# Layer 2 softmax weights double-buffered in PSUM, the carry product moved to SBUF, and the next chunk's max chain scheduled earlier on the vector engine

A Trainium2 kernel in raw Bass, reviewed for correctness before it was run.

## The reference

~~~python
import numpy as np
import jax
import jax.numpy as jnp
def _softmax(x, axis=-1):
    return jax.nn.softmax(x, axis=axis)
def _gelu(x):
    return jax.nn.gelu(x, approximate=True)
def _silu(x):
    return jax.nn.silu(x)
def _sigmoid(x):
    return jax.nn.sigmoid(x)
def _layernorm(x, axis=-1, eps=1e-05):
    m = jnp.mean(x, axis=axis, keepdims=True)
    v = jnp.var(x, axis=axis, keepdims=True)
    return (x - m) / jnp.sqrt(v + eps)
def _scatter_add(tgt, idx, src, axis=0):
    return tgt.at[idx].add(src)
def _segment_sum(src, seg, n):
    return jax.ops.segment_sum(src, seg, n)
kernel_name = 'mk_gnn_resnorm_d4_gnn_r16_d47cf1'
def setup_inputs(seed: int=0):
    np.random.seed(seed)
    _w = jnp.asarray
    def _rec_inputs():
        import jax
        import jax.numpy as jnp
        _gk = jax.random.key(seed)
        x = -0.000202 + 1 * jax.random.normal(jax.random.fold_in(_gk, 1), (6250, 64), jnp.float32)
        _s = jax.random.randint(jax.random.fold_in(_gk, 2), (50000,), 0, 6250, jnp.int32)
        _d = jax.random.randint(jax.random.fold_in(_gk, 3), (50000,), 0, 6250, jnp.int32)
        _loop = jnp.arange(6250, dtype=jnp.int32)
        src = jnp.concatenate([_s, _d, _loop])
        dst = jnp.concatenate([_d, _s, _loop])
        _o = jnp.argsort(dst, stable=True)
        src = src[_o]
        dst = dst[_o]
        edge_type_16 = jax.random.randint(jax.random.fold_in(_gk, 13), (106250,), 0, 16, jnp.int32)
        edge_type_8 = jax.random.randint(jax.random.fold_in(_gk, 14), (106250,), 0, 8, jnp.int32)
        return (x, src, dst, edge_type_16, edge_type_8)
    x, src, dst, edge_type_16, edge_type_8 = _rec_inputs()
    def _L0_gnn_setup():
        import jax, jax.numpy as jnp
        import numpy as np
        N_NODES = 6250
        N_EDGES = 62500
        D_IN = 64
        D_OUT = 64
        N_RELS = 16
        key = jax.random.key(seed)
        k1, k2, k3, k4, k5 = jax.random.split(key, 5)
        feat = jax.random.normal(k1, (N_NODES, D_IN), dtype=jnp.float32)
        weight = jax.random.normal(k2, (N_RELS, D_IN, D_OUT), dtype=jnp.float32) * 0.05
        src = jax.random.randint(k3, (N_EDGES,), 0, N_NODES)
        dst = jax.random.randint(k4, (N_EDGES,), 0, N_NODES)
        etypes = jax.random.randint(k5, (N_EDGES,), 0, N_RELS)
        return {'feat': feat, 'weight': weight, 'src': src, 'dst': dst, 'etypes': etypes}
    _L0_gnn_all = _L0_gnn_setup()
    _L0_gnn_in = {k: v for k, v in _L0_gnn_all.items() if k in ('weight',)}
    del _L0_gnn_all
    def _L1_gnn_setup():
        import jax, jax.numpy as jnp
        import numpy as np
        N_NODES = 3125
        N_EDGES = 50000
        FEAT_DIM = 64
        key = jax.random.key(seed)
        k1, k2, k3 = jax.random.split(key, 3)
        x = jax.random.normal(k1, (N_NODES, FEAT_DIM), dtype=jnp.float32)
        beta = jnp.ones((1,), dtype=jnp.float32)
        row_index = jnp.sort(jax.random.randint(k2, (N_EDGES,), 0, N_NODES, dtype=jnp.int32))
        col_index = jax.random.randint(k3, (N_EDGES,), 0, N_NODES, dtype=jnp.int32)
        return {'x': x, 'beta': beta, 'row_index': row_index, 'col_index': col_index}
    _L1_gnn_all = _L1_gnn_setup()
    _L1_gnn_in = {k: v for k, v in _L1_gnn_all.items() if k in ('beta',)}
    del _L1_gnn_all
    def _L2_gnn_setup():
        import jax, jax.numpy as jnp
        import numpy as np
        N = 3125
        E = 50000
        H = 6
        F_IN = 64
        F_OUT = 64
        NEG_SLOPE = 0.2
        key = jax.random.key(seed)
        k1, k2, k3, k4, k5 = jax.random.split(key, 5)
        x = jax.random.normal(k1, (N, F_IN), jnp.float32)
        edge_idx = jax.random.randint(k2, (2, E), 0, N, dtype=jnp.int64)
        scale = 1.0 / np.sqrt(F_IN)
        W_l = jax.random.normal(k3, (F_IN, H * F_OUT), jnp.float32) * scale
        W_r = jax.random.normal(k4, (F_IN, H * F_OUT), jnp.float32) * scale
        att = jax.random.normal(k5, (H, F_OUT), jnp.float32) * scale
        bias = jnp.zeros((F_OUT,), jnp.float32)
        return {'x': x, 'edge_idx': edge_idx, 'W_l': W_l, 'W_r': W_r, 'att': att, 'bias': bias}
    _L2_gnn_all = _L2_gnn_setup()
    _L2_gnn_in = {k: v for k, v in _L2_gnn_all.items() if k in ('W_l', 'W_r', 'att', 'bias')}
    del _L2_gnn_all
    def _L3_gnn_setup():
        import jax, jax.numpy as jnp
        import numpy as np
        N_NODES = 6250
        N_EDGES = 100000
        IN_FEAT = 64
        OUT_FEAT = 64
        NUM_RELS = 8
        NUM_BASES = 2
        key = jax.random.key(seed)
        k_feat, k_w, k_c, k_lw, k_src, k_dst, k_et = jax.random.split(key, 7)
        feat = jax.random.normal(k_feat, (N_NODES, IN_FEAT), dtype=jnp.float32)
        bound = 1.0 / np.sqrt(IN_FEAT)
        W = jax.random.uniform(k_w, (NUM_BASES, IN_FEAT, OUT_FEAT), dtype=jnp.float32, minval=-bound, maxval=bound)
        coeff = jax.random.normal(k_c, (NUM_RELS, NUM_BASES), dtype=jnp.float32)
        h_bias = jnp.zeros((OUT_FEAT,), dtype=jnp.float32)
        loop_weight = jax.random.normal(k_lw, (IN_FEAT, OUT_FEAT), dtype=jnp.float32) * (1.0 / np.sqrt(IN_FEAT))
        src = jax.random.randint(k_src, (N_EDGES,), 0, N_NODES, dtype=jnp.int32)
        dst = jax.random.randint(k_dst, (N_EDGES,), 0, N_NODES, dtype=jnp.int32)
        etypes = jax.random.randint(k_et, (N_EDGES,), 0, NUM_RELS, dtype=jnp.int32)
        return {'feat': feat, 'W': W, 'coeff': coeff, 'h_bias': h_bias, 'loop_weight': loop_weight, 'src': src, 'dst': dst, 'etypes': etypes}
    _L3_gnn_all = _L3_gnn_setup()
    _L3_gnn_in = {k: v for k, v in _L3_gnn_all.items() if k in ('W', 'coeff', 'h_bias', 'loop_weight')}
    del _L3_gnn_all
    return {'x': x, 'src': src, 'dst': dst, 'edge_type_16': edge_type_16, 'edge_type_8': edge_type_8, 'L0_gnn_weight': _L0_gnn_in['weight'], 'L1_gnn_beta': _L1_gnn_in['beta'], 'L2_gnn_W_l': _L2_gnn_in['W_l'], 'L2_gnn_W_r': _L2_gnn_in['W_r'], 'L2_gnn_att': _L2_gnn_in['att'], 'L2_gnn_bias': _L2_gnn_in['bias'], 'L3_gnn_W': _L3_gnn_in['W'], 'L3_gnn_coeff': _L3_gnn_in['coeff'], 'L3_gnn_h_bias': _L3_gnn_in['h_bias'], 'L3_gnn_loop_weight': _L3_gnn_in['loop_weight']}
def reference(x, src, dst, edge_type_16, edge_type_8, L0_gnn_weight, L1_gnn_beta, L2_gnn_W_l, L2_gnn_W_r, L2_gnn_att, L2_gnn_bias, L3_gnn_W, L3_gnn_coeff, L3_gnn_h_bias, L3_gnn_loop_weight):
    import jax
    import jax.numpy as jnp
    def _L0_gnn_ref(feat, weight, src, dst, etypes):
        import jax, jax.numpy as jnp
        import numpy as np
        N_NODES = 6250
        N_EDGES = 62500
        D_IN = 64
        D_OUT = 64
        N_RELS = 16
        h = feat[src]
        n_rels = weight.shape[0]
        e, d_out = (h.shape[0], weight.shape[2])
        def step(m, rw):
            r, w_r = rw
            mask = jnp.where(etypes == r, 1.0, 0.0).astype(h.dtype)
            m = m + mask[:, None] * (h @ w_r)
            return (m, None)
        m0 = jnp.zeros((e, d_out), dtype=h.dtype)
        m, _ = jax.lax.scan(step, m0, (jnp.arange(n_rels), weight))
        out = jax.ops.segment_sum(m, dst, num_segments=feat.shape[0])
        return out
    def _L1_gnn_ref(x, beta, row_index, col_index):
        import jax, jax.numpy as jnp
        import numpy as np
        N_NODES = 3125
        N_EDGES = 50000
        FEAT_DIM = 64
        N = x.shape[0]
        eps = 1e-08
        xn = x * jax.lax.rsqrt(jnp.sum(x * x, axis=-1, keepdims=True) + eps)
        att = beta[0] * jnp.sum(xn[row_index] * xn[col_index], axis=-1)
        m = jax.ops.segment_max(att, row_index, num_segments=N)
        m = jnp.where(jnp.isfinite(m), m, 0.0)
        e = jnp.exp(att - m[row_index])
        denom = jax.ops.segment_sum(e, row_index, num_segments=N)
        alpha = e / jnp.maximum(denom[row_index], 1e-16)
        out = jax.ops.segment_sum(alpha[:, None] * x[col_index], row_index, num_segments=N)
        return out
    def _L2_gnn_ref(x, edge_idx, W_l, W_r, att, bias):
        import jax, jax.numpy as jnp
        import numpy as np
        N = 3125
        E = 50000
        H = 6
        F_IN = 64
        F_OUT = 64
        NEG_SLOPE = 0.2
        n = x.shape[0]
        loops = jnp.arange(n, dtype=edge_idx.dtype)
        src = jnp.concatenate([edge_idx[0], loops])
        dst = jnp.concatenate([edge_idx[1], loops])
        gl = (x @ W_l).reshape(n, H, F_OUT)
        gr = (x @ W_r).reshape(n, H, F_OUT)
        s = jax.nn.leaky_relu(gl[src] + gr[dst], NEG_SLOPE)
        e = jnp.einsum('ehf,hf->eh', s, att)
        m = jax.ops.segment_max(e, dst, num_segments=n)
        p = jnp.exp(e - m[dst])
        denom = jax.ops.segment_sum(p, dst, num_segments=n)
        alpha = p / (denom[dst] + 1e-16)
        msg = alpha[:, :, None] * gl[src]
        out = jax.ops.segment_sum(msg, dst, num_segments=n)
        out = out.mean(axis=1) + bias
        return jax.nn.selu(out)
    def _L3_gnn_ref(feat, W, coeff, h_bias, loop_weight, src, dst, etypes):
        import jax, jax.numpy as jnp
        import numpy as np
        N_NODES = 6250
        N_EDGES = 100000
        IN_FEAT = 64
        OUT_FEAT = 64
        NUM_RELS = 8
        NUM_BASES = 2
        n_nodes, in_feat = feat.shape
        num_bases = coeff.shape[1]
        out_feat = W.shape[-1]
        msg = coeff[etypes][:, :, None] * feat[src][:, None, :]
        agg = jax.ops.segment_sum(msg, dst, num_segments=n_nodes)
        h = agg.reshape(n_nodes, num_bases * in_feat) @ W.reshape(num_bases * in_feat, out_feat)
        h = h + h_bias
        h = h + feat @ loop_weight
        return h
    edge_index = jnp.stack([src, dst])
    x = _layernorm(x + _L0_gnn_ref(x, L0_gnn_weight, src, dst, edge_type_16), axis=-1)
    x = _layernorm(x + _L1_gnn_ref(x, L1_gnn_beta, src, dst), axis=-1)
    x = _layernorm(x + _L2_gnn_ref(x, edge_index, L2_gnn_W_l, L2_gnn_W_r, L2_gnn_att, L2_gnn_bias), axis=-1)
    x = _layernorm(x + _L3_gnn_ref(x, L3_gnn_W, L3_gnn_coeff, L3_gnn_h_bias, L3_gnn_loop_weight, src, dst, edge_type_8), axis=-1)
    return x
_drawn_inputs = setup_inputs
def setup_inputs(seed=0):
    import zlib
    import numpy as np
    out = dict(_drawn_inputs(seed))
    spreads = {'L2_gnn_bias': (0.0, 0.1), 'L3_gnn_h_bias': (0.0, 0.295)}
    factors = {}
    for name, (base, spread) in spreads.items():
        noise = np.random.default_rng([zlib.crc32(name.encode()), seed]).standard_normal(out[name].shape)
        drawn = base * np.exp(spread * noise) if base else spread * noise
        out[name] = jnp.asarray(drawn.astype(out[name].dtype))
    for name, factor in factors.items():
        out[name] = (out[name] * factor).astype(out[name].dtype)
    return out
~~~

## The kernel before

This version passed the check below.

Parts that the change does not touch are left out, as marked.

~~~python
import math
from contextlib import ExitStack
import concourse.bass as bass
from concourse import mybir
P = 128
D = 64
N = 6250
NL = 49
NN = P * NL
E = 106250
NC = 832
EP = P * NC
CH = 16
NCH = NC // CH
R0 = 16
R3 = 8
NBS = 2
H = 6
HW = H * 65
RW = HW + H
R1 = 65 + D
BIG = 1e30
SKIP = 200000.0
GN = 7
NG = NL // GN
NB = (NN + 511) // 512
HV = 4
NX = 6
N1 = 5
NGR = CH // 4
FR = 5
N0 = 8
RA = 4
LAM, ALP = 1.0507009873554805, 1.6732632423543772
HF = ((1999, 8), (1361, 9), (1733, 7), (1117, 10), (1871, 6), (1553, 9))
TWINS = [(a_, b_) for a_ in range(len(HF)) for b_ in range(a_)]
NPR = len(TWINS)
# ... lines 38 to 59 left out
def build(nc, x, src, dst, et16, et8, w0, beta, wl, wr, att, bias2, w3, coeff, hbias, loopw, out):
# ... lines 61 to 63 left out
    ALU = mybir.AluOpType
    ACT = mybir.ActivationFunctionType
    AX = mybir.AxisListType.X
    def dram(name, shape, dt=F32):
        return nc.dram_tensor(name, shape, dt).ap()
# ... lines 69 to 79 left out
    with ExitStack() as ctx:
        names = ["tu", "m3", "ata", "att", "ao", "ab", "ae", "am", "ap", "ar", "at", "ax", "bad", "edges", "f1", "f2", "fin", "fina", "flag", "fr",
                 "i0", "init", "kn", "lp", "ma", "mp", "mv", "n0", "n1", "n3", "na", "oe", "of", "ofo", "or", "orl", "ot",
                 "outd", "ox", "oz", "p1", "p2", "pbad", "pe", "pf", "pl", "pm", "pmd", "pt", "q1", "q2",
                 "rl", "rowg", "rows", "t2", "to", "tua", "u", "uo", "ut", "uta", "v", "w0in", "wpd", "wpz", "wts",
                 "wv", "wva", "x1", "xdi", "si", "again", "xt", "xta", "xtt", "y0ea", "y0ev", "y0pa", "y0pv", "y0t", "y0x", "sx",
# ... lines 86 to 92 left out
        S = {n: ctx.enter_context(nc.semaphore("k_" + n)) for n in names}
        def sb(name, shape, dt=F32):
            return ctx.enter_context(nc.sbuf_tensor(name, shape, dt))
# ... lines 96 to 101 left out
        X = sb("X", [P, NL, D])
        R = sb("R", [P, NL, D])
# ... lines 104 to 108 left out
        KH = sb("KH", [P, P])
        LOH = sb("LOH", [P, NL])
# ... lines 111 to 123 left out
        WB = sb("WB", [P, D])
        LW = sb("LW", [P, 2, D])
        WLR = sb("WLR", [P, H * D])
        WS = sb("WS", [D, H * D])
# ... lines 128 to 141 left out
        ARENA = 38400
        AR = sb("AR", [P, ARENA])
# ... lines 144 to 154 left out
        PS = [ctx.enter_context(nc.psum_tensor(f"ps{i}", [P, 512], F32)) for i in range(8)]
# ... lines 156 to 171 left out
        AF = AR[:, 0:NC * 2].bitcast(I32)
# ... lines 173 to 193 left out
        HS = arena(20000, len(HF), NC).bitcast(I32)
        HD = arena(20000 + len(HF) * NC, len(HF), NC).bitcast(I32)
# ... lines 196 to 199 left out
        IO = arena(5000, NN).bitcast(I32)
        CN = arena(5000 + NN, NN)
        JJ = arena(5000 + 2 * NN, NN)
        RR = arena(5000 + 3 * NN, NC, 4).bitcast(I32)
# ... lines 204 to 400 left out
        NBUF = 4
        GB = arena(13200, NBUF, CH * D)
# ... lines 403 to 497 left out
        WAB = arena(30300, 2, RA * D)
# ... lines 499 to 502 left out
        YB = ((4, 5), (6, 1))
# ... lines 504 to 737 left out
        def soft1(e, c, i):
            Gv = g1v(c)
            Sv = S1[:, c % 3, :].rearrange("p (j d) -> p j d", j=CH)
            Sp = S1[:, (c - 1) % 3, :].rearrange("p (j d) -> p j d", j=CH)
            pe_ = pf1[:, c % 2, :]
            if i == 7 and c == 0:
                return
# ... lines 745 to 757 left out
            elif i == 6:
                m = v.tensor_tensor(pe_[:, 0:CH], e1, m1, ALU.subtract)
            elif i == 7:
                m = v.scalar_tensor_tensor(out=pe_[:, CH:CH + 1], in0=Sp[:, CH - 1, 65:66], scalar=Bn[:, c * CH:c * CH + 1],
                                           in1=m1[:, 0:1], op0=ALU.add, op1=ALU.subtract)
            else:
# ... lines 764 to 769 left out
        def exp1_a(e, c):
            n_ = CH + 1 if c else CH
            e.wait_ge(S["q1"], q1_at(c) + (8 if c else 7))
            s.activation(pw1[:, c % 2, 0:n_], pf1[:, c % 2, 0:n_], ACT.Exp).then_inc(S["x1"], 1)
            s.activation(pf1[:, c % 2, 0:n_], pf1[:, c % 2, 0:n_], ACT.Exp).then_inc(S["x1"], 1)
        def px1(e, c):
            Gv = g1v(c)
            pe_ = pw1[:, c % 2, 0:CH]
            e.wait_ge(S["x1"], 2 * (c + 1))
            v.tensor_tensor(sum1(c)[:, 0:D, :].rearrange("p d j -> p j d"), Gv[:, :, 0:D],
                            bc(pe_.unsqueeze(2), [P, CH, D]), ALU.mult).then_inc(S["p1"], 1)
            v.tensor_copy(sum1(c)[:, D, :], pe_).then_inc(S["p1"], 1)
        def step1(e, c, i):
            if i == 0:
# ... lines 784 to 790 left out
        KE = arena(15400, P)
        LOE = arena(15600, NL)
# ... lines 793 to 947 left out
                            ALU.mult).then_inc(S["mv"], 1)
            mr = fr[:, aw:aw + heads]
            e.wait_ge(S["rowg"], 16 * L)
            e.wait_ge(S["mv"], (L - 1) * 5 + heads + 2)
            c.then(lambda: v.tensor_tensor(Mx, mr, mc, ALU.max))
            c.hold()
            v.tensor_tensor(w1, mr, Mx, ALU.subtract).then_inc(S["mv"], 1)
            v.tensor_tensor(w2, mc, Mx, ALU.subtract).then_inc(S["mv"], 1)
            frv = fr[:, 0:aw].rearrange("p (h d) -> p h d", h=heads)
            tv = Ts.rearrange("p (h d) -> p h d", h=heads)
            e.wait_ge(S["ma"], 3 * L)
            c.up(v.tensor_tensor(frv, frv, bc(w1.unsqueeze(2), [P, heads, 65]), ALU.mult))
            e.wait_ge(S["mp"], 2 * L)
            c.up(v.tensor_tensor(tv, PS[2][:, 0:aw].rearrange("p (h d) -> p h d", h=heads),
                                 bc(w2.unsqueeze(2), [P, heads, 65]), ALU.mult))
            c.then(lambda: v.tensor_tensor(frv, frv, tv, ALU.add))
            c.hold()
            if L == 2:
                v.tensor_copy(mr, Mx).then_inc(S["fr"], 1)
        def mend_soft_t(e, L, heads, base):
            aw = heads * 65
            fr, dgm, mk, Ts = mend_tiles(heads, base)[0:4]
            e.wait_ge(S["mv"], (L - 1) * 5 + heads)
            for i in range((heads + 2) // 3):
                k_ = min(3, heads - 3 * i)
                m = t.matmul(PS[i][:, 0:k_ * P], ones[:], dgm[:, 3 * i:3 * i + k_, :].rearrange("p a b -> p (a b)"),
                             start=True, stop=True)
            m.then_inc(S["mp"], 1)
            e.wait_ge(S["mv"], (L - 1) * 5 + heads + 2)
            t.matmul(PS[2][:, 0:aw], Cq[:], Ts, start=True, stop=True).then_inc(S["mp"], 1)
        def mend_soft_a(e, L, heads, base):
            fr, dgm, mk, Ts, mseg, mc, Mx, w1, w2 = mend_tiles(heads, base)
            e.wait_ge(S["mv"], (L - 1) * 5 + heads + 1)
            s.activation(mseg, mseg, ACT.Exp).then_inc(S["ma"], 1)
            e.wait_ge(S["mv"], (L - 1) * 5 + heads + 4)
            s.activation(w1, w1, ACT.Exp).then_inc(S["ma"], 1)
            s.activation(w2, w2, ACT.Exp).then_inc(S["ma"], 1)
        def mend_row_g(e, L, st, heads, base, nbuf):
            stored_all(e, L, nbuf)
            gather(mend_tiles(heads, base)[0], st[:], fixg[:], "rowg")
        NG1 = arena(23400, 2, GN * 66)
        den = arena(24400, GN)
        xq = arena(24420, 2, 512)
        rl = arena(25500, 2, 3 * 512)
        eto = arena(28600, 2, 512)
        WP = arena(30000, 2, 3 * P)
        VP = arena(30800, 2, 32)
        K1 = 13
        T1 = S1[:, (NCH - 1) % 3, :].rearrange("p (j d) -> p j d", j=CH)[:, CH - 1, :]
        def nodes1_v(e, q):
            nb = NG1[:, q % 2, :].rearrange("p (l d) -> p l d", l=GN)
            sl = slice(q * GN, (q + 1) * GN)
            c = n1c
            e.wait_ge(S[f"nod_{q % 2}"], 1 * 16 * GN * len(range(q % 2, NG, 2)) + 16 * GN * (q // 2 + 1))
            e.wait_ge(S["ec"], q + 1)
            c.then(lambda: v.copy_predicated(nb[:, :, 0:65], bc(has1[:, sl].unsqueeze(2), [P, GN, 65]),
                                             CP1[:, q, :].rearrange("p (l d) -> p l d", l=GN)))
            c.then(lambda: v.tensor_scalar(den, nb[:, :, D], 1e-16, None, op0=ALU.max))
            c.then(lambda: v.reciprocal(den, den))
            c.then(lambda: v.tensor_tensor(nb[:, :, 0:D], nb[:, :, 0:D], bc(den.unsqueeze(2), [P, GN, D]), ALU.mult))
            c.then(lambda: v.tensor_tensor(nb[:, :, 0:D], nb[:, :, 0:D], X[:, sl, :], ALU.add))
            norm_v(e, c, nb[:, :, 0:D], X[:, sl, :], (S["na"], 2 * NG + q + 1))
        def own_t_t(e, q):
            e.wait_ge(S["n1"], K1 * (q + 1))
            if q >= 2:
                e.wait_ge(S["ox"], 2 * (q - 1))
            for l, w, i in pairs_of(q * GN, GN):
                m = t.transpose(PS[q % 2][0:w * D, i * P:(i + 1) * P], xv[:, l * D:(l + w) * D], ident[:])
            m.then_inc(S["ot"], 1)
        def own_t_a(e, q):
            e.wait_ge(S["ot"], q + 1)
            e.wait_ge(S["wpz"], 6)
            if q >= 2:
                e.wait_ge(S["oe"], 2 * q - 2)
            for rows, lo, hi in ((P, 0, 3 * P), (D, 3 * P, 4 * P)):
                s.copy(xq[0:rows, q % 2, lo:hi], PS[q % 2][0:rows, lo:hi]).then_inc(S["ox"], 1)
        def own_z_t(e, u):
            q, hf = divmod(u, 2)
            w_ = (4 - hf) * P
            e.wait_ge(S["ox"], 2 * (q + 1))
            e.wait_ge(S["wpd"], 64)
            for ch in range(3):
                if 3 * u + ch >= 4:
                    e.wait_ge(S["orl"], 3 * u + ch - 3)
                t.matmul(PS[2 + (3 * u + ch) % 4][:, 0:w_], WP[:, hf, ch * P:(ch + 1) * P], xq[:, q % 2, 0:w_],
                         start=True, stop=True).then_inc(S["oz"], 1)
        def own_z_a(e, u):
            w_ = (4 - u % 2) * P
            if u >= 2:
                e.wait_ge(S["oe"], u - 1)
            for ch in range(3):
                e.wait_ge(S["oz"], 3 * u + ch + 1)
                s.activation(rl[:, u % 2, ch * 512:ch * 512 + w_], PS[2 + (3 * u + ch) % 4][:, 0:w_],
                             ACT.Relu).then_inc(S["orl"], 1)
        def own_e_t(e, u):
            q, hf = divmod(u, 2)
            n = 4 - hf
            w_ = n * P
            e.wait_ge(S["orl"], 3 * u + 3)
            if u:
                e.wait_ge(S["ofo"], u)
            for ch in range(3):
                t.matmul(PS[6][32 * ch:32 * ch + 32, 0:w_], A8[:, ch, :], rl[:, u % 2, ch * 512:ch * 512 + w_],
                         start=True, stop=True)
            t.matmul(PS[6][96:128, 0:w_], VP[:, hf, :], xq[:, q % 2, 0:w_], start=True, stop=True).then_inc(S["oe"], 1)
            e.wait_ge(S["ofo"], u + 1)
            if u:
                e.wait_ge(S["or"], u)
            for i in range(n):
                m = t.transpose(PS[7][:, i * P:(i + 1) * P], eto[:, u % 2, i * P:(i + 1) * P], ident[:])
            m.then_inc(S["of"], 1)
        def own_e_a(e, u):
            w_ = (4 - u % 2) * P
            e.wait_ge(S["oe"], u + 1)
            if u >= 2:
                e.wait_ge(S["of"], u - 1)
            s.copy(eto[:, u % 2, 0:w_], PS[6][:, 0:w_]).then_inc(S["ofo"], 1)
        def own_r_v(e, u):
            q, hf = divmod(u, 2)
            n = 4 - hf
            view = PS[7][:, 0:n * P].rearrange("p (i t x) -> p i x t", i=n, t=4)[:, :, 0:H, :]
            cols = slice(q * GN + hf, q * GN + hf + 2 * n - 1, 2)
            e.wait_ge(S["of"], u + 1)
            v.reduce_sum(es[:, cols, :], view, AX).then_inc(S["or"], 1)
        XS = arena(0, NX, CH * P)
        xi2 = arena(12300, P)
        S2 = arena(13312, 2, CH * RW)
        XT2 = arena(25984, 6, 512)
        RL2 = arena(29056, 5, 3 * 512)
        eb = arena(36736, H, CH)
        mf2 = arena(36832, H, CH)
        mb2 = arena(36928, H, CH)
        Bb = arena(37024, H * CH + 1)
        Bf = Bb[:, 0:H * CH].rearrange("p (h j) -> p h j", h=H)
        pf2 = arena(37216, 2, H * (CH + 1))
        pw2 = PS[5][:, 0:H * (CH + 1)]
        tmp2 = PS[5][:, 112:112 + HW].rearrange("p (h d) -> p h d", h=H)
        ETs = arena(37810, 512)
        logits = PS[7][:].rearrange("p (i q x) -> p x q i", i=4, q=4)[:, 0:H]
        B2 = 4 * CH * P
        T2 = S2[:, (NCH - 1) % 2, :].rearrange("p (j d) -> p j d", j=CH)[:, CH - 1, :]
        def xsv(c):
            return XS[:, c % NX, :].rearrange("p (j d) -> p j d", j=CH)
        def s2v(c):
            return S2[:, c % 2, :].rearrange("p (j d) -> p j d", j=CH)
        def p2v(c):
            return pf2[:, c % 2, 0:H * CH].rearrange("p (h j) -> p h j", h=H)
        def q2_at(c):
            return 6 * c - 2 if c else 0
        def p2_end(c):
            return 9 * c + 8
        def g2_chunk(e, c, general):
            for j in range(CH):
                if c >= NX and j % 2 == 0:
                    e.wait_ge(S["p2"], p2_end(c - NX) - 7 + j // 2)
                    e.wait_ge(S["ap"], 33 * (c - NX) + 1 + 2 * (j + 2))
                sem = f"g_{2 * (c % NX) + j // 8}"
                gather(xsv(c)[:, j, :], xt2, Si[:, c * CH + j:c * CH + j + 1], "to" if general else sem)
            if general:
                e.wait_ge(S["to"], 16 * CH * (NCH + c + 1))
                for j in range(CH):
                    gather(xsv(c)[:, j, D:P], xd, Dd[:, c * CH + j:c * CH + j + 1], f"g_{2 * (c % NX) + j // 8}")
        def fill2(e, c, j):
            cur, prv = xsv(c), xsv(c - 1)
            if j % 8 == 0:
                k = 2 * (c % NX) + j // 8
                e.wait_ge(S[f"g_{k}"], gathered_before(2, k) + 8 * CH * (c // NX + 1))
            if c == 0 and j == 0:
                e.wait_ge(S["xdi"], 32)
                v.tensor_copy(cur[:, 0, D:P], xi2[:, 0:D]).then_inc(S["f2"], 1)
                return
            e.wait_ge(S["f2"], 16 * c + j)
            v.copy_predicated(cur[:, j, D:P], bc(gi[:, c * CH + j:c * CH + j + 1], [P, D]),
                              cur[:, j - 1, D:P] if j else prv[:, CH - 1, D:P]).then_inc(S["f2"], 1)
        def pt_t(e, u):
            c, q = divmod(u, NGR)
            if q % 2 == 0:
                e.wait_ge(S["f2"], 16 * c + 4 * q + 8)
            if u >= 2:
                e.wait_ge(S["at"], u - 1)
            for i in range(4):
                m = t.transpose(PS[u % 2][:, i * P:(i + 1) * P], xsv(c)[:, 4 * q + i, :], ident[:])
            m.then_inc(S["pt"], 1)
        def pt_a(e, u):
            e.wait_ge(S["pt"], u + 1)
            if u >= 6:
                e.wait_ge(S["pe"], (u - 6) // NGR + 1)
            s.copy(XT2[:, u % 6, :], PS[u % 2][:]).then_inc(S["at"], 1)
        def pm_t(e, u, ch):
            k = 3 * u + ch
            if ch == 0:
                e.wait_ge(S["at"], u + 1)
            if k >= 3:
                e.wait_ge(S["ar"], k - 2)
            t.matmul(PS[2 + k % 3][:], WLR[:, ch * P:(ch + 1) * P], XT2[:, u % 6, :], start=True, stop=True).then_inc(S["pm"], 1)
        def pm_a(e, u, ch):
            k = 3 * u + ch
            e.wait_ge(S["pm"], k + 1)
            if ch == 0 and u >= 5:
                e.wait_ge(S["pe"], (u - 5) // NGR + 1)
            s.activation(RL2[:, u % 5, ch * 512:(ch + 1) * 512], PS[2 + k % 3][:], ACT.Relu).then_inc(S["ar"], 1)
        def pe_t(e, c, ch):
            if ch == 0 and c:
                e.wait_ge(S["ae"], c)
            for q in range(NGR):
                u = c * NGR + q
                e.wait_ge(S["ar"], 3 * u + 3)
                w_, m_ = (A8[:, ch, :], RL2[:, u % 5, ch * 512:(ch + 1) * 512]) if ch < 3 else (Vm[:], XT2[:, u % 6, :])
                m = t.matmul(PS[6][32 * q:32 * q + 32, :], w_, m_, start=(ch == 0), stop=(ch == 3))
            if ch == 3:
                m.then_inc(S["pe"], 1)
        def pe_a(e, c):
            e.wait_ge(S["pe"], c + 1)
            if c:
                e.wait_ge(S["pf"], c)
            s.copy(ETs, PS[6][:]).then_inc(S["ae"], 1)
        def pf_t(e, c):
            e.wait_ge(S["ae"], c + 1)
            if c:
                e.wait_ge(S["q2"], q2_at(c - 1) + (5 if c > 1 else 4))
            for i in range(4):
                m = t.transpose(PS[7][:, i * P:(i + 1) * P], ETs[:, i * P:(i + 1) * P], ident[:])
            m.then_inc(S["pf"], 1)
        def pf_a(e, c):
            e.wait_ge(S["pf"], c + 1)
            s.copy(eb.rearrange("p h (q i) -> p h q i", q=4), logits).then_inc(S["ab"], 1)
        def chunk2_t(e, c):
            for q in range(NGR):
                u = c * NGR + q
                pt_t(e, u)
                if u == 0:
                    continue
                for ch in range(3):
                    pm_t(e, u - 1, ch)
                    if c and q == 1:
                        pe_t(e, c - 1, ch)
                if c and q == 1:
                    pe_t(e, c - 1, 3)
                    pf_t(e, c - 1)
        def chunk2_a(e, c, i):
            q, k = divmod(i, 4)
            if i == 16:
                if c:
                    pe_a(e, c - 1)
                return
            if i == 17:
                if c:
                    pf_a(e, c - 1)
                return
            u = c * NGR + q
            if k == 0:
                pt_a(e, u)
            elif u:
                pm_a(e, u - 1, k - 1)
        A_ORDER = (0, 1, 2, 3, 4, 5, 6, 7, 16, 17, 8, 9, 10, 11, 12, 13, 14, 15)
        def soft2(e, c, i):
            Sp = s2v(c - 1)
            pq = pf2[:, c % 2, H * CH:H * CH + H]
            if c == 0 and i in (1, 5):
                return
            n = q2_at(c) + (i - 1 if c == 0 and i else i)
            if n:
                e.wait_ge(S["q2"], n)
            if i == 0:
                e.wait_ge(S["ab"], c + 1)
                e.wait_ge(S["init"], 17)
                if c:
                    e.wait_ge(S["am"], c)
                m = v.tensor_copy(Bf[:, :, 1:CH], bc(Bn[:, c * CH + 1:(c + 1) * CH].unsqueeze(1), [P, H, CH - 1]))
            elif i == 1:
                m = v.scalar_tensor_tensor(out=eb[:, :, 0], in0=Sp[:, CH - 1, HW:], scalar=Bn[:, c * CH:c * CH + 1],
                                           in1=eb[:, :, 0], op0=ALU.add, op1=ALU.max)
            elif i == 2:
                m = v.tensor_tensor_scan(mf2.rearrange("p h j -> p (h j)"), Bf.rearrange("p h j -> p (h j)"),
                                         eb.rearrange("p h j -> p (h j)"), -BIG, ALU.add, ALU.max)
            elif i == 3:
                m = v.tensor_tensor_scan(mb2.rearrange("p h j -> p (h j)")[:, ::-1], Bb[:, 1:][:, ::-1],
                                         mf2.rearrange("p h j -> p (h j)")[:, ::-1], -BIG, ALU.add, ALU.max)
            elif i == 4:
                m = v.tensor_tensor(p2v(c).rearrange("p h (q i) -> p h q i", q=4), logits,
                                    mb2.rearrange("p h (q i) -> p h q i", q=4), ALU.subtract)
            else:
                m = v.scalar_tensor_tensor(out=pq, in0=Sp[:, CH - 1, HW:], scalar=Bn[:, c * CH:c * CH + 1],
                                           in1=mb2[:, :, 0], op0=ALU.add, op1=ALU.subtract)
            m.then_inc(S["q2"], 1)
        def exp2_a(e, c):
            n_ = H * (CH + 1) if c else H * CH
            e.wait_ge(S["q2"], q2_at(c + 1))
            if c:
                e.wait_ge(S["p2"], p2_end(c - 1))
            s.activation(pw2[:, 0:n_], pf2[:, c % 2, 0:n_], ACT.Exp).then_inc(S["ax"], 1)
            s.activation(pf2[:, c % 2, 0:n_], pf2[:, c % 2, 0:n_], ACT.Exp).then_inc(S["ax"], 1)
            if c >= 2:
                e.wait_ge(S[f"s_{c % 2}"], stored_before(2, c % 2) + 16 * (c // 2))
            if c >= 2:
                e.wait_ge(S["p2"], p2_end(c - 2) + 1)
            s.copy(s2v(c)[:, :, HW:].rearrange("p j h -> p h j"), mb2).then_inc(S["am"], 1)
        def carry2(e, c):
            pq = pw2[:, H * CH:H * CH + H]
            e.wait_ge(S["ax"], 2 * c + 1)
            e.wait_ge(S["t2"], 16 * c - 1)
            v.tensor_tensor(tmp2, s2v(c - 1)[:, CH - 1, 0:HW].rearrange("p (h d) -> p h d", h=H),
                            bc(pq.unsqueeze(2), [P, H, 65]), ALU.mult).then_inc(S["p2"], 1)
        def px2(e, c, k):
            n = HV
            cols = slice(2 * k, 2 * k + 2)
            pe_ = pw2[:, 0:H * CH].rearrange("p (h j) -> p j h", h=H)
            if k == 0:
                e.wait_ge(S["ax"], 2 * c + 1)
                if c >= 2:
                    e.wait_ge(S[f"s_{c % 2}"], stored_before(2, c % 2) + 16 * (c // 2))
            v.tensor_tensor(s2v(c)[:, cols, 0:n * 65].rearrange("p j (h d) -> p j h d", h=n)[:, :, :, 0:D],
                            bc(xsv(c)[:, cols, 0:D].unsqueeze(2), [P, 2, n, D]),
                            bc(pe_[:, cols, 0:n].unsqueeze(3), [P, 2, n, D]), ALU.mult).then_inc(S["p2"], 1)
        def px2_a(e, c, i):
            Sv, pe_ = s2v(c), p2v(c)
            if i == 0:
                if c >= 2:
                    e.wait_ge(S[f"s_{c % 2}"], stored_before(2, c % 2) + 16 * (c // 2))
                    e.wait_ge(S["p2"], p2_end(c - 2) + 1)
                e.wait_ge(S["ax"], 2 * c + 2)
                s.copy(Sv[:, :, 0:HW].rearrange("p j (h d) -> p j h d", h=H)[:, :, :, D].rearrange("p j h -> p h j"),
                       pe_).then_inc(S["ap"], 1)
                return
            j, h = divmod(i - 1, H - HV)
            h += HV
            s.activation(Sv[:, j, h * 65:h * 65 + D], xsv(c)[:, j, 0:D], ACT.Copy, scale=pe_[:, h, j:j + 1]).then_inc(S["ap"], 1)
        def step2(e, c, j):
            if c == 0 and j == 0:
                return
            Sv = s2v(c)
            if j % 2 == 0 or (c == 0 and j == 1):
                e.wait_ge(S["p2"], p2_end(c) - 7 + j // 2)
            e.wait_ge(S["ap"], 33 * c + 1 + 2 * (j + 1))
            if c or j > 1:
                e.wait_ge(S["t2"], 16 * c + j - 1)
            if j == 0:
                m = v.tensor_tensor(Sv[:, 0, 0:HW], Sv[:, 0, 0:HW], tmp2.rearrange("p h d -> p (h d)"), ALU.add)
            else:
                m = v.scalar_tensor_tensor(out=Sv[:, j, 0:HW], in0=Sv[:, j - 1, 0:HW],
                                           scalar=gf[:, c * CH + j:c * CH + j + 1], in1=Sv[:, j, 0:HW],
                                           op0=ALU.mult, op1=ALU.add)
            m.then_inc(S["t2"], 1)
        def layer2_v(e):
            vc.hold()
            v.memset(Bb, -BIG).then_inc(S["init"], 1)
            for c in range(4):
                for j in range(CH):
                    fill2(e, c, j)
            for i in range(6):
                soft2(e, 0, i)
            for c in range(NCH):
                if c:
                    carry2(e, c)
                px2(e, c, 0)
                for j in range(CH):
                    if c + 4 < NCH:
                        fill2(e, c + 4, j)
                    step2(e, c, j)
                    if j % 2 == 0 and j + 2 < CH:
                        px2(e, c, j // 2 + 1)
                    if c + 1 < NCH and j >= CH - 8 and j - (CH - 8) < 6:
                        soft2(e, c + 1, j - (CH - 8))
                    if c == NCH - 1 and j < 13:
                        if j == 0:
                            e.wait_ge(S["am"], NCH)
                        mend_max_v(e, vc, 2, T2, H, B2, j)
        def layer2_a(e):
            for c in range(2):
                for i in A_ORDER:
                    chunk2_a(e, c, i)
            exp2_a(e, 0)
            at = 0
            for n, i in enumerate(A_ORDER):
                chunk2_a(e, 2, i)
                while at * 18 < (n + 1) * 33:
                    px2_a(e, 0, at)
                    at += 1
            for c in range(NCH - 1):
                if c == NCH - 3:
                    for ch in range(3):
                        pm_a(e, NCH * NGR - 1, ch)
                exp2_a(e, c + 1)
                at = 0
                for n, i in enumerate(A_ORDER):
                    if c + 3 < NCH:
                        chunk2_a(e, c + 3, i)
                    elif c == NCH - 3 and n in (7, 9):
                        (pe_a if n == 7 else pf_a)(e, NCH - 1)
                    while at * 18 < (n + 1) * 33:
                        px2_a(e, c + 1, at)
                        at += 1
        def layer2_t(e):
            for c in range(NCH):
                chunk2_t(e, c)
            for ch in range(3):
                pm_t(e, NCH * NGR - 1, ch)
            for ch in range(4):
                pe_t(e, NCH - 1, ch)
            pf_t(e, NCH - 1)
        def layer2_g(e, general):
            e.wait_ge(S["xt"], 64 * NG)
            gather(xi2, xt2, Dd[:, 0:1], "xdi")
            for c in range(NCH):
                g2_chunk(e, c, general)
        def layer2_y(e):
            for c in range(NCH):
                e.wait_ge(S["am"], c + 1)
                n = CH // 4 if c == NCH - 1 else CH
                for j in range(0, CH, n):
                    e.wait_ge(S["t2"], 16 * c + j + n - 1)
                    load(e, columns_view(s2, c * CH + j, n), S2[:, c % 2, j * RW:(j + n) * RW], f"s_{c % 2}")
        N2 = arena(13312, 2, GN * RW)
        U = arena(20200, 2, GN * H * D)
        TU = arena(28400, GN, H * D)
        wv = arena(31100, 6, GN * H)
        O2 = arena(31400, 2, GN * D)
        O3 = arena(32300, GN, D)
        RO = arena(36000, GN, D)
        KW, KF, HT = 10, 9, 3
        def ut(q, b):
            return arena((25600, 33000)[q % 2] + b * P, P)
        def heads(x):
            return x.rearrange("p (l h) -> p l h", h=H)
        def sums2(q):
            return N2[:, q % 2, :].rearrange("p (l d) -> p l d", l=GN)
        def head2_v(e, q):
            nb = sums2(q)
            sl = slice(q * GN, (q + 1) * GN)
            mm, w1, w3_ = heads(wv[:, 4, :]), heads(wv[:, q % 2, :]), heads(wv[:, 2 + q % 2, :])
            c = wvc
            e.wait_ge(S[f"nod_{q % 2}"], 2 * 16 * GN * len(range(q % 2, NG, 2)) + 16 * GN * (q // 2 + 1))
            c.then(lambda: v.tensor_tensor(mm, nb[:, :, HW:], es[:, sl, :], ALU.max))
            c.then(lambda: v.tensor_tensor(w1, nb[:, :, HW:], mm, ALU.subtract))
            c.up(v.tensor_tensor(w3_, es[:, sl, :], mm, ALU.subtract))
        def weighted_v(e, q):
            w1, w3_, dd = heads(wv[:, q % 2, :]), heads(wv[:, 2 + q % 2, :]), heads(wv[:, 5, :])
            nv = sums2(q)[:, :, 0:HW].rearrange("p l (h d) -> p l h d", h=H)
            sl = slice(q * GN, (q + 1) * GN)
            Uv = U[:, q % 2, :].rearrange("p (l h d) -> p l h d", l=GN, h=H)
            Tv = TU.rearrange("p l (h d) -> p l h d", h=H)
            c = wvc
            e.wait_ge(S["wva"], 2 * (q + 1))
            c.up(v.tensor_tensor(dd, nv[:, :, :, D], w1, ALU.mult))
            c.then(lambda: v.tensor_tensor(dd, dd, w3_, ALU.add))
            c.then(lambda: v.tensor_scalar(dd, dd, 1e-16, float(H), op0=ALU.add, op1=ALU.mult))
            c.then(lambda: v.reciprocal(dd, dd))
            c.then(lambda: v.tensor_tensor(w3_, w3_, dd, ALU.mult))
            c.up(v.tensor_tensor(w1, w1, dd, ALU.mult))
            if q >= 2:
                e.wait_ge(S["ut"], 6 * (q - 1))
            c.then(lambda: v.tensor_tensor(Uv, nv[:, :, :, 0:D], bc(w1.unsqueeze(3), [P, GN, H, D]), ALU.mult))
            if q:
                e.wait_ge(S["u"], q)
            tuc.up(v.tensor_tensor(Tv[:, :, 0:HT, :], bc(X[:, sl, :].unsqueeze(2), [P, GN, HT, D]),
                                   bc(w3_[:, :, 0:HT].unsqueeze(3), [P, GN, HT, D]), ALU.mult))
        def weighted_sum_v(e, q):
            e.wait_ge(S["wv"], KW * (q + 1))
            e.wait_ge(S["tu"], q + 1)
            e.wait_ge(S["tua"], GN * (H - HT) * (q + 1))
            v.tensor_tensor(U[:, q % 2, :], U[:, q % 2, :], TU.rearrange("p l d -> p (l d)"), ALU.add).then_inc(S["u"], 1)
        def head2_a(e, q):
            w1, w3_ = wv[:, q % 2, :], wv[:, 2 + q % 2, :]
            e.wait_ge(S["wv"], KW * q + 3)
            s.activation(w1, w1, ACT.Exp).then_inc(S["wva"], 1)
            s.activation(w3_, w3_, ACT.Exp).then_inc(S["wva"], 1)
        def weighted_a(e, q):
            w3_ = heads(wv[:, 2 + q % 2, :])
            e.wait_ge(S["wv"], KW * q + 8)
            if q:
                e.wait_ge(S["u"], q)
            for l in range(GN):
                for h in range(HT, H):
                    s.activation(TU[:, l, h * D:(h + 1) * D], X[:, q * GN + l, :], ACT.Copy,
                                 scale=w3_[:, l, h:h + 1]).then_inc(S["tua"], 1)
        UB = [(b0, min(4, 3 * GN - b0)) for b0 in range(0, 3 * GN, 4)]
        def projected_t(e, q):
            e.wait_ge(S["u"], q + 1)
            for n, (b0, bn) in enumerate(UB):
                k = 6 * q + n
                if k >= 2:
                    e.wait_ge(S["uta"], k - 1)
                for i in range(bn):
                    m = t.transpose(PS[k % 2][:, i * P:(i + 1) * P], U[:, q % 2, (b0 + i) * P:(b0 + i + 1) * P], ident[:])
                m.then_inc(S["ut"], 1)
            e.wait_ge(S["uta"], 6 * (q + 1))
            if q >= 2:
                e.wait_ge(S["fin"], 1 + KF * (q - 2))
            for l in range(GN):
                for ch in range(3):
                    m = t.matmul(PS[2 + q % 2][:, l * D:(l + 1) * D], ut(q, 3 * l + ch), W2[:, ch, :],
                                 start=(ch == 0), stop=(ch == 2))
            m.then_inc(S["uo"], 1)
        def projected_a(e, q):
            for n, (b0, bn) in enumerate(UB):
                k = 6 * q + n
                e.wait_ge(S["ut"], k + 1)
                if n == 0 and q >= 2:
# ... lines 1446 to 1475 left out
        def finish_a(e, q):
            o2 = O2[:, q % 2, :].rearrange("p (l d) -> p l d", l=GN)
            e.wait_ge(S["fin"], KF * q + 1)
            if q:
                e.wait_ge(S["fin"], KF * (q - 1) + 3)
            s.activation(O3, o2, ACT.Exp, bias=lna).then_inc(S["fina"], 1)
            s.activation(RO, o2, ACT.Relu, scale=LAM).then_inc(S["fina"], 1)
        def norm2_a(e, q):
            e.wait_ge(S["fin"], KF * q + 9)
            s.activation(rs, rs, ACT.Ln).then_inc(S["fina"], 1)
            e.wait_ge(S["fina"], 4 * q + 3)
            s.activation(rs, rs, ACT.Exp, scale=-0.5).then_inc(S["fina"], 1)
        S3 = arena(0, 3, CH * NBS * D)
        E8 = arena(6200, NC).bitcast(I32)
# ... lines 1490 to 1944 left out
        def _(e):
# ... lines 1946 to 1952 left out
            e.wait_ge(S["init"], 5)
            v.memset(zrow[0:1, HW:], -BIG).then_inc(S["init"], 1)
            v.memset(zr1[:], 0.0).then_inc(S["init"], 1)
            e.wait_ge(S["init"], 7)
# ... lines 1957 to 2184 left out
_INS = ["x", "src", "dst", "edge_type_16", "edge_type_8", "L0_gnn_weight", "L1_gnn_beta", "L2_gnn_W_l", "L2_gnn_W_r",
        "L2_gnn_att", "L2_gnn_bias", "L3_gnn_W", "L3_gnn_coeff", "L3_gnn_h_bias", "L3_gnn_loop_weight"]
def kernel(**inputs):
# ... lines 2188 to 2192 left out
    for name in _INS:
# ... lines 2194 to 2203 left out
        args.append(nc.dram_tensor("in_" + name, a.shape, mybir.dt.from_np(a.dtype), kind="ExternalInput").ap())
    args.append(nc.dram_tensor("out_0", (NN, D), mybir.dt.float32, kind="ExternalOutput").ap())
# ... lines 2206 to 2209 left out
~~~

## The change

The change lets the scalar engine compute the exponentials of chunk c+1 while the vector engine is still forming the weighted products of chunk c. `pw2` becomes two 102-column buffers chosen by `c % 2`, so `exp2_a` needs to wait only for the products of two chunks ago. `tmp2`, the carried row, moves to a free stretch of the SBUF arena to make room. The six `soft2` steps of the next chunk move to j = 8 to 10, around `step2`, so their result is ready earlier.

~~~diff
--- before.py
+++ after.py
@@ -1079,10 +1079,10 @@
         mb2 = arena(36928, H, CH)
         Bb = arena(37024, H * CH + 1)
         Bf = Bb[:, 0:H * CH].rearrange("p (h j) -> p h j", h=H)
         pf2 = arena(37216, 2, H * (CH + 1))
-        pw2 = PS[5][:, 0:H * (CH + 1)]
-        tmp2 = PS[5][:, 112:112 + HW].rearrange("p (h d) -> p h d", h=H)
+        pw2 = [PS[5][:, b * 128:b * 128 + H * (CH + 1)] for b in range(2)]
+        tmp2 = arena(12440, HW).rearrange("p (h d) -> p h d", h=H)
         ETs = arena(37810, 512)
         logits = PS[7][:].rearrange("p (i q x) -> p x q i", i=4, q=4)[:, 0:H]
         B2 = 4 * CH * P
         T2 = S2[:, (NCH - 1) % 2, :].rearrange("p (j d) -> p j d", j=CH)[:, CH - 1, :]
@@ -1232,27 +1232,27 @@
             m.then_inc(S["q2"], 1)
         def exp2_a(e, c):
             n_ = H * (CH + 1) if c else H * CH
             e.wait_ge(S["q2"], q2_at(c + 1))
-            if c:
-                e.wait_ge(S["p2"], p2_end(c - 1))
-            s.activation(pw2[:, 0:n_], pf2[:, c % 2, 0:n_], ACT.Exp).then_inc(S["ax"], 1)
+            if c >= 2:
+                e.wait_ge(S["p2"], p2_end(c - 2))
+            s.activation(pw2[c % 2][:, 0:n_], pf2[:, c % 2, 0:n_], ACT.Exp).then_inc(S["ax"], 1)
             s.activation(pf2[:, c % 2, 0:n_], pf2[:, c % 2, 0:n_], ACT.Exp).then_inc(S["ax"], 1)
             if c >= 2:
                 e.wait_ge(S[f"s_{c % 2}"], stored_before(2, c % 2) + 16 * (c // 2))
             if c >= 2:
                 e.wait_ge(S["p2"], p2_end(c - 2) + 1)
             s.copy(s2v(c)[:, :, HW:].rearrange("p j h -> p h j"), mb2).then_inc(S["am"], 1)
         def carry2(e, c):
-            pq = pw2[:, H * CH:H * CH + H]
+            pq = pw2[c % 2][:, H * CH:H * CH + H]
             e.wait_ge(S["ax"], 2 * c + 1)
             e.wait_ge(S["t2"], 16 * c - 1)
             v.tensor_tensor(tmp2, s2v(c - 1)[:, CH - 1, 0:HW].rearrange("p (h d) -> p h d", h=H),
                             bc(pq.unsqueeze(2), [P, H, 65]), ALU.mult).then_inc(S["p2"], 1)
         def px2(e, c, k):
             n = HV
             cols = slice(2 * k, 2 * k + 2)
-            pe_ = pw2[:, 0:H * CH].rearrange("p (h j) -> p j h", h=H)
+            pe_ = pw2[c % 2][:, 0:H * CH].rearrange("p (h j) -> p j h", h=H)
             if k == 0:
                 e.wait_ge(S["ax"], 2 * c + 1)
                 if c >= 2:
                     e.wait_ge(S[f"s_{c % 2}"], stored_before(2, c % 2) + 16 * (c // 2))
@@ -1302,13 +1302,15 @@
                 px2(e, c, 0)
                 for j in range(CH):
                     if c + 4 < NCH:
                         fill2(e, c + 4, j)
+                    if c + 1 < NCH and 8 <= j < 11:
+                        soft2(e, c + 1, 2 * j - 16)
                     step2(e, c, j)
+                    if c + 1 < NCH and 8 <= j < 11:
+                        soft2(e, c + 1, 2 * j - 15)
                     if j % 2 == 0 and j + 2 < CH:
                         px2(e, c, j // 2 + 1)
-                    if c + 1 < NCH and j >= CH - 8 and j - (CH - 8) < 6:
-                        soft2(e, c + 1, j - (CH - 8))
                     if c == NCH - 1 and j < 13:
                         if j == 0:
                             e.wait_ge(S["am"], NCH)
                         mend_max_v(e, vc, 2, T2, H, B2, j)
~~~

## The check

The check is the build for the chip, then a run in the instruction-level simulator with its race detector on. The run must end, and the outputs must be finite and agree with the reference within bounds. The ways it can end:

A. it passes
B. a data race: two accesses to the same memory (SBUF, PSUM or DRAM) that nothing orders, a PSUM bank conflict among them
C. a semaphore race: a wait that different increments can meet, or an increment or clear that is not ordered with a wait and can change what the wait sees
D. deadlock or hang: instructions wait on each other for ever, whether the build finds the cycle, the simulator stops, or the run times out
E. NaN or inf turns up in an output or on the way
F. wrong values: finite, but they differ from the reference by more than the check allows
G. a read of memory that was never written or still holds another tile's data, or an access out of bounds
H. the build refuses the kernel: no space, an operand or instruction that the hardware rules do not allow, or a check of the builder such as low-precision accumulation
I. the chip stops the program with an error

## The review, before the run

**PS[5], the place that deserves the least trust.** Both new buffers lie in one bank: `PS[5][:, b * 128:b * 128 + H * (CH + 1)]` covers columns 0–101 and 128–229, on all 128 partitions. ACT writes them in `exp2_a`; DVE reads them in `carry2` and `px2`.

By bytes the reuse is ordered. `exp2_a(c)` waits `p2_end(c - 2)`, which is the last `px2` of the previous user of that half. Readers wait `ax >= 2c+1`.

By bank the order is gone:
- In the old version `exp2_a(c+1)` waited `p2_end(c)`. The old schedule also put `soft2(c+1,5)` at j=13, after `px2(c,7)` at j=12. ACT therefore never wrote bank 5 while DVE had reads of it outstanding.
- In the new version `soft2(c+1,5)` is issued at j=10, before `px2(c,6)` (end of j=10) and `px2(c,7)` (j=12).
- The write of `exp2_a(c+1)` needs `q2 >= 6c+10`, which `soft2(c+1,5)` supplies, and `p2 >= 9(c-1)+8`, which is the previous chunk.
- For c=0, `exp2_a(1)` has no `p2` wait at all. `px2(0,6)` and `px2(0,7)` read within columns 0–95 while ACT may write columns 128–229.
- ACT program order does not help. `px2_a(c,32)` precedes `exp2_a(c+1)`, but no `px2_a` waits for `px2(c,6)` or `px2(c,7)`.

The Trainium skill's PSUM page says that two different engines on one bank and 32-partition quadrant collide even at disjoint columns, ScalarE against VectorE included. Disjoint column halves are therefore no protection; a second bank would be needed. The other PSUM traffic of the layer 2 chunks shown here hands over whole banks: `PS[u % 2]`, `PS[2 + k % 3]`, and PS[6] and PS[7] through `ae`, `ab`, `pf` and `q2`.

**tmp2 in SBUF.** It covers 12440–12829. `XS` ends at 12288, `xi2` at 12428, and `S2` starts at 13312. The mend tiles start at 8192; the shapes visible suggest a few thousand words, so they should end before 12288. `step2(c,0)` waits `p2 >= 9c+1`, so the carry (9c) has landed. The next carry waits `t2 >= 16(c+1)-1`, after that read. Safe as far as the shown code goes.

**q2 counts.** Chunk 0 gives four increments and every later chunk six, matching `q2_at`. Each `soft2` waits for its predecessor, and the new order keeps i = 0..5. Safe.

**mb2, eb, pf2.** `soft2(c+1,0)` waits `am >= c+1`, so the copy out of `mb2` is done. All `px2_a(c-1)` precede that copy on ACT, so the `pf2` half is free. `pf_a(c+1)` rewrites `eb` only after `pf_t` has waited for `soft2(c,4)`. Safe.

**S2 halves.** The copy of the maxima and `px2_a` keep their own waits on the store and on `p2_end(c - 2) + 1`. They did not depend on the removed wait.

**Deadlock.** `soft2(c+1,0)` now precedes `step2(c,8)` and needs `ab >= c+2`. ACT issues that `pf_a(c+1)` at position n=9, after 17 `px2_a` instructions, none of which waits on `step2(c,8)`. The PE side needs fills made at chunk c-2 and `soft2(c,4)`. At the tail, `pf_a(NCH-1)` is issued beside `px2_a(NCH-2)`, in time for chunk NCH-2. No cycle found.

**Semaphores.** `ax`, `p2`, `q2` and `t2` each have one incrementing engine and monotone waits. Safe.

**Shapes, rules and numerics.** `pw2` is a list indexed at all three visible uses. Each `px2` has one PSUM input. The arithmetic is unchanged, and every column read was written: for c=0 only 96 columns, and no carry is read.

The remaining doubt is whether the race detector judges ScalarE and VectorE by bank or only by bytes. By bytes the change looks clean.

A 0.30, B 0.60, C 0.01, D 0.03, E 0.01, F 0.02, G 0.01, H 0.01, I 0.01

Forecast: B

## The result

The version failed with a data race.

~~~text
PsumBankConflict: PSUM bank conflict (core 0): Activation WRITE(ps5) and the earlier DVE READ(ps5) both use PSUM bank 5, partitions 0-31, and nothing orders them: the earlier instruction is DVE instruction #2089 and engine Activation is only synchronized with DVE instructions through #2083. Two engines may not access one 2048-byte PSUM bank within the same 32-partition quadrant at the same time, reads included and whether or not their bytes overlap (here partitions 0-127 on DVE and 0-127 on Activation): the bank is one single-ported RAM per partition and the hardware does not arbitrate. On trn2 the NEFF runs to completion and NRT reports TRAINIUM_NC_ERROR_TYPE_PSUM_COLLISION (NRT_EXEC_COMPLETED_WITH_ERR, code 1004), a colliding read can return corrupted data and a colliding Activation or DVE write is mostly dropped; measured for every pairing of a PE write, an Activation read or write and a DVE read or write in one block, clean across quadrants and across banks. Order the two with a semaphore wait, or put them on different banks. (neuron-cc's scheduler fences such pairs, in a pass concourse does not run; Tile serializes the accesses to each PSUM bank.)
Prior Instruction I-57369 : DVE TensorTensor out=[dt.float32@AR_set+18856:[[38400, 128], [396, 2], [65, 4], [1, 64]]] in=[dt.float32@AR_set+1792:[[38400, 128], [128, 2], [0, 4], [1, 64]], dt.float32@ps5_set+14:[[512, 128], [1, 2], [16, 4], [0, 64]]] op=AluOpType.mult  update:S[k_p2]++1
Current Instruction I-32592 : ACT Activation wait:S[k_q2]>=10 out=[dt.float32@ps5_set+128:[[512, 128], [1, 102]]] in=[dt.float32@AR_set+37318:[[38400, 128], [1, 102]], 0, 1, 0] func=ActivationFunctionType.Exp  update:S[k_ax]++1
~~~

## The repair

A later version passed the same check. Against the failing version:

~~~diff
--- before.py
+++ after.py
@@ -1074,22 +1074,22 @@
         S2 = arena(13312, 2, CH * RW)
         XT2 = arena(25984, 6, 512)
         RL2 = arena(29056, 5, 3 * 512)
         eb = arena(36736, H, CH)
         mf2 = arena(36832, H, CH)
         mb2 = arena(36928, H, CH)
         Bb = arena(37024, H * CH + 1)
         Bf = Bb[:, 0:H * CH].rearrange("p (h j) -> p h j", h=H)
         pf2 = arena(37216, 2, H * (CH + 1))
-        pw2 = [PS[5][:, b * 128:b * 128 + H * (CH + 1)] for b in range(2)]
-        tmp2 = arena(12440, HW).rearrange("p (h d) -> p h d", h=H)
+        pw2 = [PS[5 + 2 * b][:, 0:H * (CH + 1)] for b in range(2)]
+        tmp2 = PS[5][:, 112:112 + HW].rearrange("p (h d) -> p h d", h=H)
         ETs = arena(37810, 512)
-        logits = PS[7][:].rearrange("p (i q x) -> p x q i", i=4, q=4)[:, 0:H]
+        logits = PS[6][:].rearrange("p (i q x) -> p x q i", i=4, q=4)[:, 0:H]
         B2 = 4 * CH * P
         T2 = S2[:, (NCH - 1) % 2, :].rearrange("p (j d) -> p j d", j=CH)[:, CH - 1, :]
         def xsv(c):
             return XS[:, c % NX, :].rearrange("p (j d) -> p j d", j=CH)
         def s2v(c):
             return S2[:, c % 2, :].rearrange("p (j d) -> p j d", j=CH)
         def p2v(c):
             return pf2[:, c % 2, 0:H * CH].rearrange("p (h j) -> p h j", h=H)
         def q2_at(c):
@@ -1142,37 +1142,35 @@
             t.matmul(PS[2 + k % 3][:], WLR[:, ch * P:(ch + 1) * P], XT2[:, u % 6, :], start=True, stop=True).then_inc(S["pm"], 1)
         def pm_a(e, u, ch):
             k = 3 * u + ch
             e.wait_ge(S["pm"], k + 1)
             if ch == 0 and u >= 5:
                 e.wait_ge(S["pe"], (u - 5) // NGR + 1)
             s.activation(RL2[:, u % 5, ch * 512:(ch + 1) * 512], PS[2 + k % 3][:], ACT.Relu).then_inc(S["ar"], 1)
         def pe_t(e, c, ch):
             if ch == 0 and c:
-                e.wait_ge(S["ae"], c)
+                e.wait_ge(S["q2"], q2_at(c - 1) + (5 if c > 1 else 4))
             for q in range(NGR):
                 u = c * NGR + q
                 e.wait_ge(S["ar"], 3 * u + 3)
                 w_, m_ = (A8[:, ch, :], RL2[:, u % 5, ch * 512:(ch + 1) * 512]) if ch < 3 else (Vm[:], XT2[:, u % 6, :])
                 m = t.matmul(PS[6][32 * q:32 * q + 32, :], w_, m_, start=(ch == 0), stop=(ch == 3))
             if ch == 3:
                 m.then_inc(S["pe"], 1)
         def pe_a(e, c):
             e.wait_ge(S["pe"], c + 1)
             if c:
                 e.wait_ge(S["pf"], c)
             s.copy(ETs, PS[6][:]).then_inc(S["ae"], 1)
         def pf_t(e, c):
             e.wait_ge(S["ae"], c + 1)
-            if c:
-                e.wait_ge(S["q2"], q2_at(c - 1) + (5 if c > 1 else 4))
             for i in range(4):
-                m = t.transpose(PS[7][:, i * P:(i + 1) * P], ETs[:, i * P:(i + 1) * P], ident[:])
+                m = t.transpose(PS[6][:, i * P:(i + 1) * P], ETs[:, i * P:(i + 1) * P], ident[:])
             m.then_inc(S["pf"], 1)
         def pf_a(e, c):
             e.wait_ge(S["pf"], c + 1)
             s.copy(eb.rearrange("p h (q i) -> p h q i", q=4), logits).then_inc(S["ab"], 1)
         def chunk2_t(e, c):
             for q in range(NGR):
                 u = c * NGR + q
                 pt_t(e, u)
                 if u == 0:
~~~

## Which parts matter

Each of these was run through the same check:

- only the part of the repair at lines 1083 to 1086 (from `pw2 = [PS[5][:, b * 128:b * 128 + H * (CH + 1)] for b in range(2)]`) of the failing version: failed with a data race ("PsumBankConflict: PSUM bank conflict (core 0): PE WRITE(ps7) and the earlier DVE READ(ps7) both use PSUM bank 7, partitions 0-31, and nothing orders them: the earlier instruction is DVE instruction #2115 and engine PE is only synchronized with DVE instructions through #2083. Two engines may not access one 2048-byte PSUM bank within the same 32-partition quadrant at the same time, reads included and whether or not their bytes overlap (here partitions 0-127 on DVE and 0-127 on PE): the bank is one single-ported RAM per partition and the hardware does not a")
- only the part of the repair at lines 1151 to 1151 (from `e.wait_ge(S["ae"], c)`) of the failing version: failed with a data race, as before
- only the part of the repair at lines 1166 to 1169 (from `if c:`) of the failing version: failed with a data race, as before
- the repair without its part at lines 1083 to 1086 (from `pw2 = [PS[5][:, b * 128:b * 128 + H * (CH + 1)] for b in range(2)]`) of the failing version: failed with a data race, as before
- the repair without its part at lines 1151 to 1151 (from `e.wait_ge(S["ae"], c)`) of the failing version: failed with a data race ("PsumBankConflict: PSUM bank conflict (core 0): PE WRITE(ps6) and the earlier DVE READ(ps6) both use PSUM bank 6, partitions 0-31, and nothing orders them: the earlier instruction is DVE instruction #4357 and engine PE is only synchronized with DVE instructions through #4328. Two engines may not access one 2048-byte PSUM bank within the same 32-partition quadrant at the same time, reads included and whether or not their bytes overlap (here partitions 0-127 on DVE and 0-31 on PE): the bank is one single-ported RAM per partition and the hardware does not ar")
- the repair without its part at lines 1166 to 1169 (from `if c:`) of the failing version: failed with a data race ("PsumBankConflict: PSUM bank conflict (core 0): PE WRITE(ps7) and the earlier DVE READ(ps7) both use PSUM bank 7, partitions 0-31, and nothing orders them: the earlier instruction is DVE instruction #2115 and engine PE is only synchronized with DVE instructions through #2083. Two engines may not access one 2048-byte PSUM bank within the same 32-partition quadrant at the same time, reads included and whether or not their bytes overlap (here partitions 0-127 on DVE and 0-127 on PE): the bank is one single-ported RAM per partition and the hardware does not a")

## Why

**The fault.** `pw2 = [PS[5][:, b * 128:b * 128 + H * (CH + 1)] for b in range(2)]` gives two buffers that do not overlap in bytes but share one PSUM bank. Two further edits removed the ordering that kept ACT's writes of that bank away from DVE's reads:

- `exp2_a` now waits `p2_end(c - 2)`, and only for `c >= 2`. Before, it waited `p2_end(c - 1)` for every `c` above 0.
- The `soft2(c+1)` steps moved to j = 8..10. The last, `soft2(e, c + 1, 2 * j - 15)` with i = 5, is issued at j=10. Before, it was issued at j=13, after `px2(c,7)` at j=12, so the `q2` wait alone would have covered all the `px2` reads.

**The printed pair.**
- The write waits `S[k_q2]>=10`, which is `q2_at(2)`, and starts at `ps5_set+128`. It is `exp2_a(1)` writing `pw2[1]`.
- The read writes `AR_set+18856`. 18856 − 13312 = 5544 = 14·396, which is column 14 of the first `S2` half. Its inputs are `AR_set+1792` (14·128, `XS` slot 0) and `ps5_set+14`. It is `px2(0,7)`.

**The numbers.** `q2` reaches 10 after four steps of chunk 0 and six of chunk 1, that is at `soft2(1,5)`. After it DVE issues `px2(0,6)`, `fill2(4,11)`, `step2(0,11)`, `fill2(4,12)`, `step2(0,12)` and `px2(0,7)`. That is six instructions, and #2083 + 6 = #2089, which matches the message. By the same count `px2(0,6)` is unordered too.

**The repair.** `pw2 = [PS[5 + 2 * b][:, 0:H * (CH + 1)] for b in range(2)]` puts the halves in banks 5 and 7. `exp2_a(c+1)` then writes the bank that chunk c's `px2` does not read, and `p2_end(c - 2)` is the right wait for reuse. This is a cure: the two halves no longer share a bank.

Bank 7 held the transposed logits, so the repair also empties it:
- `logits` and the transposes of `pf_t` move to `PS[6]`, the bank where `pe_t` accumulates.
- `pe_t` now waits for `soft2(c-1,4)`, the DVE read of the logits, through `q2`. That wait also implies the old `ae` wait, through `ab`, `pf` and `ae`. The same wait is no longer needed in `pf_t`.

The runs show that all three parts are needed:
- The `pw2`/`tmp2`/`logits` lines alone fail with PE writing `ps7` against a DVE read, because the transposes still land in the bank that now holds `pw2[1]`. The repair without the `pf_t` part fails the same way.
- Without the `pe_t` wait, PE writes `ps6` against a DVE read.
- The `pe_t` part alone, the `pf_t` part alone, and the repair without the `pw2` lines each leave the first race in place.

**Not settled.** `tmp2` going back to `PS[5]` was only run together with `pw2` and `logits`. Nothing in the message concerns `tmp2`, and no run shows whether its SBUF place at 12440 was sound. With `tmp2` in bank 5 the code is still ordered: for even c above 0, `exp2_a(c)` waits for `soft2(c,5)`, which comes after `step2(c-1,0)` on DVE.

A smaller cure would keep both halves in bank 5 and restore `if c: e.wait_ge(S["p2"], p2_end(c - 1))`, giving up the overlap (not run).

## On a chip

Yes, it can do harm. The Trainium skill's PSUM page reports ScalarE and VectorE colliding on one bank and quadrant even at disjoint columns: the run ends with status 1004, colliding reads mostly return wrong data, and writes are mostly dropped, though a write that collides only with a read landed intact. Nothing shown says whether these two instructions overlap in time on every run of this kernel.

## The review in hindsight

The review was right, and the deciding step was to separate bytes from banks: "By bytes the reuse is ordered", then "By bank the order is gone". It placed `soft2(c+1,5)` at j=10 ahead of `px2(c,6)` and `px2(c,7)`. It also noted that "For c=0, `exp2_a(1)` has no `p2` wait at all." The tool reported exactly `exp2_a(1)` against `px2(0,7)`, and by instruction count `px2(0,6)` is exposed as well.

One weakness is the 0.30 left on a pass, on the ground that the detector might judge only by bytes. The review had already cited the bank × quadrant rule, and the failing lines broke it on the first trip.

Its remark that "a second bank would be needed" is what the repair did. It did not say that no bank was free, so that one had to be emptied first. A restored `p2` wait would have been another way (not run).

## What to carry to other kernels

When a PSUM buffer is doubled, count banks, not columns: two column halves of one 2 KiB bank on the same partitions allow no overlap between two engines, because the hazard is per bank and 32-partition quadrant. When a wait is loosened and the instruction that feeds another wait is moved earlier in the same change, list which accesses of the bank, reads and writes, each remaining wait still covers, beginning with the first trips where guarded waits are skipped. When a buffer moves into a bank that already has a user, and that user is moved out, move that user's writes, reads and reuse wait together; here each part left out gave a new bank conflict or kept the old one.
